# A change to a kernel

A Trainium2 kernel in raw Bass. Each change is traced through the code before it is run; then its result is given, and at the end why.

## The inputs

From the reference program:

~~~python
kernel_name = 'mk_dlrm_tower_d1_rec_r8_ae8b43'
~~~

The reference program's inputs, by name, type and shape:

~~~text
dense_ctx: float32 [512, 16]
ids: int32 [512, 39]
tbl_0: float32 [12500, 16]
tbl_1: float32 [12500, 16]
tbl_2: float32 [1000, 16]
tbl_3: float32 [1250, 16]
tbl_4: float32 [1250, 16]
tbl_5: float32 [1000, 16]
tbl_6: float32 [1250, 16]
tbl_7: float32 [125000, 16]
tbl_8: float32 [125000, 16]
tbl_9: float32 [1000, 16]
tbl_10: float32 [125000, 16]
tbl_11: float32 [125000, 16]
tbl_12: float32 [1250, 16]
tbl_13: float32 [125000, 16]
tbl_14: float32 [1250, 16]
tbl_15: float32 [1000, 16]
tbl_16: float32 [1250, 16]
tbl_17: float32 [12500, 16]
tbl_18: float32 [1000, 16]
tbl_19: float32 [12500, 16]
tbl_20: float32 [125000, 16]
tbl_21: float32 [1250, 16]
tbl_22: float32 [1250, 16]
tbl_23: float32 [12500, 16]
tbl_24: float32 [1000, 16]
tbl_25: float32 [1000, 16]
tbl_26: float32 [12500, 16]
tbl_27: float32 [1250, 16]
tbl_28: float32 [12500, 16]
tbl_29: float32 [125000, 16]
tbl_30: float32 [125000, 16]
tbl_31: float32 [12500, 16]
tbl_32: float32 [125000, 16]
tbl_33: float32 [125000, 16]
tbl_34: float32 [1250, 16]
tbl_35: float32 [12500, 16]
tbl_36: float32 [12500, 16]
tbl_37: float32 [1250, 16]
tbl_38: float32 [1000, 16]
W_top1: float32 [400, 512]
b_top1: float32 [512]
W_top2: float32 [512, 256]
b_top2: float32 [256]
W_top3: float32 [256, 1]
L0_rec_W0: float32 [128, 1521]
L0_rec_b0: float32 [128]
L0_rec_W1: float32 [128, 4992]
L0_rec_b1: float32 [128]
L0_rec_W2: float32 [128, 4992]
L0_rec_b2: float32 [128]
~~~

## The kernel

This version passes the check below. Parts that the changes do not touch are left out, as marked.

~~~python
from contextlib import ExitStack
import numpy as np
import concourse.bass as bass
from concourse import mybir
F32 = mybir.dt.float32
F32R = mybir.dt.float32r
I32 = mybir.dt.int32
ALU = mybir.AluOpType
ACT = mybir.ActivationFunctionType
AX_X = mybir.AxisListType.X
VOCABS = [12500, 12500, 1000, 1250, 1250, 1000, 1250, 125000, 125000, 1000, 125000, 125000, 1250,
          125000, 1250, 1000, 1250, 12500, 1000, 12500, 125000, 1250, 1250, 12500, 1000, 1000, 12500,
          1250, 12500, 125000, 125000, 12500, 125000, 125000, 1250, 12500, 12500, 1250, 1000]
B, FIELDS, D, H = 512, 39, 16, 128
CTX = 16
N1, N2 = 512, 256
COLS = B * D
CW = 512
CHUNKS = COLS // CW
CB = CW // D
HALF_CHUNKS = CHUNKS // 2
# ... lines 22 to 29 stand in the diff
QT = -(-SHIFTS // SPT)
QT_LAST = (SPT - 1) * FIELDS
# ... lines 32 to 34 left out
GF = 512 // H
GROUPS = -(-FIELDS // GF)
D_GROUPS = (1, 4, 6, 9)
A_GROUPS = (0, 2, 3, 5, 7, 8)
ND, NA = len(D_GROUPS), len(A_GROUPS)
D_RING, A_RING = 2, 3
# ... lines 41 to 44 left out
PART_AT = {HALF_CHUNKS: 0, CHUNKS - 1: 1}
FPG = 128 // CB
GATHERS = -(-FIELDS // FPG)
HALF_G = GATHERS // 2
LAST_G = CB * (FIELDS - FPG * (GATHERS - 1))
FPG0 = 128 // BLK_B
GATHERS0 = -(-FIELDS // FPG0)
X_ROWS0 = FIELDS + FPG0 * (GATHERS0 - 1)
# ... lines 53 to 78 stand in the diff
FIRST_DIAG_AT = {(0, 1): 1, (1, 1): 2, (1, 3): 3}
FIRST_PRODUCTS_AT = {(0, 2): 2, (0, 3): 3}
SECOND_PRODUCTS_AT = {(2, 2): (0,), (2, 3): (1, 2), (3, 0): (3, 4), (3, 1): (5, 6)}
WARM_UP = 8
GATHER_AT = ((0, 1), (0, 3), (1, 1), (1, 2), (1, 3), (2, 1), (2, 3), (3, 1), (3, 2), (3, 3))
# ... lines 84 to 86 left out
W2_FIRST = FIELDS - W2_STEP * (W2_LOADS - 1)
def fields_of(g):
    return range(g * GF, min(FIELDS, (g + 1) * GF))
D_FIELDS = [j for g in D_GROUPS for j in fields_of(g)]
D_ENDS = [sum(len(fields_of(g)) for g in D_GROUPS[:d + 1]) for d in range(ND)]
# ... lines 92 to 99 stand in the diff
assert all(len(fields_of(g)) == GF for g in A_GROUPS) and DUP == FPG * HALF_G and W2_FIRST > 0
assert len(GATHER_AT) == GATHERS and len(FIRST_GATHER_AT) == GATHERS + HALF_G
def build(nc, picks0, picks, tables, x_first, x_rows, w0a, w0b, w1, w2, biases, b1_row, ctx_in, wt1, wt1c, bt1, wt2, bt2, wt3,
          ident_in, mask_in, out):
    with ExitStack() as stack:
        def sb(name, shape, dt=F32):
            return stack.enter_context(nc.sbuf_tensor(name, shape, dt))
        def ps(name):
            return stack.enter_context(nc.psum_tensor(name, [128, 512], F32))
        def sem(name):
            return stack.enter_context(nc.semaphore(name))
# ... lines 111 to 125 left out
        bias2d = sb("bias2d", [128, 1])
        b1_rows = sb("b1_rows", [128, H])
        no_bias = sb("no_bias", [128, H])
        bt1_sb = sb("bt1_sb", [128, N1 // 128])
# ... lines 130 to 136 stand in the diff
        x1_hi = sb("x1_hi", [128, 2, CW], F32R)
        x1_lo = sb("x1_lo", [128, 2, CW], F32R)
        xt = sb("xt", [128, 2, BLKS, FIELDS])
# ... lines 140 to 149 stand in the diff
        y_sb = products[0:1, N1 // 128 + N2 // 128, :]
        wt1_sb = shifted[:, 0:3, :]
        wt2_sb = shifted[:, 3:5, :].rearrange("p a (t n) -> p (a t) n", n=N2)
        wt1c_sb, ctx_sb = shifted[0:CTX, 5, :], shifted[0:CTX, 6, :]
        quad_ps, g_ps = ps("quad_ps"), ps("g_ps")
        xt_ps, z3_ps = quad_ps[:, 0:BLKS * FIELDS], quad_ps[:, 256:512]
# ... lines 156 to 161 stand in the diff
        first_written = [sem(f"first_written{i}") for i in range(BLKS)]
        first_loaded = [sem(f"first_loaded{i}") for i in range(BLKS)]
        first_products, first_summed, first_diag = sem("first_products"), sem("first_summed"), sem("first_diag")
        gathered = [[sem(f"gathered_{half}{buf}") for buf in range(BUFS)] for half in ("first", "second")]
        written = [sem("written_first"), sem("written_second")]
        w0_loaded, late_loaded, small_loaded = sem("w0_loaded"), sem("late_loaded"), sem("small_loaded")
        w1_loaded = [sem(f"w1_loaded{part}") for part in range(3)]
        w0_ready, bias_ready = sem("w0_ready"), sem("bias_ready")
        w1_hi_ready, w1_lo_ready = sem("w1_hi_ready"), sem("w1_lo_ready")
        diag_set = sem("diag_set")
        x_loaded = [sem("x_loaded_first"), sem("x_loaded_second")]
        rows_loaded, rows_ready = sem("rows_loaded"), sem("rows_ready")
        products_ready, products_used = sem("products_ready"), sem("products_used")
# ... lines 175 to 186 stand in the diff
        out_written = sem("out_written")
        block = stack.enter_context(nc.Block())
        def buf_of(m):
# ... lines 190 to 195 stand in the diff
        def _(pool):
            def pick_rows(m, u):
                ids_now = ids_sb[:, bass.ds(m, 1), :].rearrange("p a g -> p (a g)")
                if not (isinstance(m, int) and m < 3):
# ... lines 200 to 203 left out
            def gather(m, u, g):
                parts, half, buf = 128 if g < GATHERS - 1 else LAST_G, g // HALF_G, buf_of(m)
                if g in (0, HALF_G):
                    if not (isinstance(m, int) and m < 3):
                        pool.wait_ge(written[half], 32 * (m - 1))
# ... lines 209 to 222 left out
            def add(n, i, k):
# ... lines 224 to 230 left out
                to = parts[:, i % 2, now:now + GF, :]
                if k >= ADDS - KEEP:
                    to = left[:, :, now:now + GF].rearrange("p h k -> p k h")
                nc.gpsimd.tensor_tensor(to, parts[:, i % 2, now:now + GF, :], parts[:, i % 2, more:more + GF, :],
                                        ALU.add).then_inc(pool_added, 1)
            def body(n, order=(), at=GATHER_AT):
                for i in range(BLKS):
                    for k in range(ADDS):
                        add(n, i, k)
                        for place, (m, u, g) in zip(at, order):
                            if place == (i, k):
                                gather(m, u, g)
# ... lines 243 to 266 left out
        def _(sp):
            def value(count):
                return count if isinstance(count, int) else sp.snap(sp.to_reg(count))
# ... lines 270 to 277 left out
            def load_first(i):
                sp.wait_ge(first_written[i], 48)
                cols = slice(128 * i, 128 * (i + 1))
                for s in range(SPT):
                    rows = slice(FIELDS * s, FIELDS * (s + 1))
# ... lines 283 to 287 left out
            def write_x(m, half):
                buf, there = buf_of(m), value(gathers_until(m))
                sp.wait_ge(gathered[half][buf], there)
                def write(row, g0, g1, parts):
                    dst = bass.AP(x_rows.tensor, m * XC + row * CW, [[D, parts], [FPG * CW, g1 - g0], [1, D]])
                    sp.dma_start(dst, emb[0:parts, buf, g0:g1, :]).then_inc(written[half], 16)
                if half == 0:
                    write(0, 0, HALF_G, 128)
                    write(FIELDS, 0, HALF_G, 128)
                else:
                    write(FPG * HALF_G, HALF_G, GATHERS - 1, 128)
                    write(FPG * (GATHERS - 1), GATHERS - 1, GATHERS, LAST_G)
            def load_x(m):
# ... lines 301 to 303 left out
                if isinstance(m, int) and m == 1:
                    sp.wait_ge(first_products, BLKS)
                    sp.wait_ge(transposed, BLKS)
                else:
                    before, multiplied = value(stored(m - 1)), value(QT * (m - 1))
                    sp.wait_ge(transposed, before)
                    sp.wait_ge(products_ready, multiplied)
                for half, (t0, t1) in enumerate(((0, FIRST_TILES), (FIRST_TILES, QT))):
                    for s in reversed(range(SPT)):
                        rows = slice(FIELDS * s, FIELDS * (s + 1))
                        src = bass.AP(x_rows.tensor, m * XC + (s * QT + t0) * CW, [[CW, FIELDS], [CW, t1 - t0], [1, CW]])
                        sp.dma_start(shifted[rows, t0:t1, :], src).then_inc(x_loaded[half], 16)
                        if half == 0 and s == SPT - 1:
                            for common in range(SPT):
# ... lines 318 to 331 stand in the diff
            sp.dma_start(ident[:, :], ident_in).then_inc(small_loaded, 16)
            sp.dma_start(mask[:, :], mask_in).then_inc(small_loaded, 16)
            sp.dma_start(b1_rows[:, :], b1_row.to_broadcast([128, H])).then_inc(small_loaded, 16)
# ... lines 335 to 341 left out
            write_x(2, 1)
            load_x(2)
            late = ((bt1_sb[:, :], bt1), (bt2_sb[:, :], bt2), (wt3_sb[:, :], wt3))
            for dst, src in late:
# ... lines 346 to 354 stand in the diff
                    write_x(n + 2, 1)
# ... lines 356 to 363 stand in the diff
            with sp.Fori(HALF_CHUNKS // 2, CHUNKS // 2 - 2) as h:
                for u in range(2):
                    body(2 * h + u, u)
            body(CHUNKS - 4, 0)
# ... lines 368 to 370 left out
            sp.wait_ge(products_ready, QT * (CHUNKS - 1))
            for dst, src in ((wt1_sb, wt1), (wt1c_sb, wt1c), (wt2_sb, wt2), (ctx_sb, ctx_in)):
                sp.dma_start(dst, src).then_inc(mlp_loaded, 16)
            sp.wait_ge(mlp_stored, N1 // 128 + N2 // 128 + 1)
            sp.dma_start(out, y_sb[:, :]).then_inc(out_written, 16)
            sp.wait_ge(out_written, 16)
        @block.vector
        def _(dve):
# ... lines 379 to 387 left out
            def multiply_first(i):
                dve.wait_ge(first_loaded[i], 32 * SPT)
                cols = slice(128 * i, 128 * (i + 1))
                rows = rows3[:, cols].unsqueeze(1).to_broadcast([PK, QT, 128])
                nc.vector.tensor_tensor(products[0:PK, :, cols], shifted[0:PK, :, cols], rows, ALU.mult
                                        ).then_inc(first_products, 1)
            def low_first(i):
                dve.wait_ge(x1_hi_ready, i + 1)
                cols = slice(128 * i, 128 * (i + 1))
                nc.vector.scalar_tensor_tensor(x1_lo[:, 0, cols], quad_ps[:, cols], bias_sb[:, 0:1],
                                               x1_hi[:, 0, cols].bitcast(F32), ALU.add, ALU.subtract
# ... lines 399 to 406 stand in the diff
                nc.vector.scalar_tensor_tensor(x1_lo[:, u, :], quad_ps[:, :], bias_sb[:, 0:1],
                                               x1_hi[:, u, :].bitcast(F32), ALU.add, ALU.subtract
# ... lines 409 to 412 left out
            def add_group(n, u, i, d):
                q = BLKS * n + i
                dve.wait_ge(d_filled, ND * q + d + 1)
                if d == 0:
                    if is_zero(n):
                        dve.wait_ge(xt_ready, i + 1)
                    elif i == 0:
                        dve.wait_ge(xt_ready, stored(n))
                    if not (isinstance(q, int) and q < 2):
                        dve.wait_ge(x2t_ready, q - 1)
                for at, j in enumerate(fields_of(D_GROUPS[d])):
# ... lines 424 to 428 left out
                    if k >= NDF - 2:
                        now = left[:, :, k % 2]
                        if k == NDF - 2 and not is_zero(q):
                            dve.wait_ge(x2t_ready, q)
                    nc.vector.scalar_tensor_tensor(now, d_ps[d % D_RING][:, H * at:H * (at + 1)], xt[:, u, i, j:j + 1],
                                                   before, ALU.mult, ALU.add).then_inc(vector_added, 1)
            def reduce_parts(n, i):
                q = BLKS * n + i
                dve.wait_ge(staged_ready, NA * (q + 1))
# ... lines 438 to 444 stand in the diff
                    for d in range(ND):
# ... lines 446 to 454 left out
                        if (i, d) in FIRST_PRODUCTS_AT:
# ... lines 456 to 470 stand in the diff
                        if last and (i, d) == BIAS_Z1_AT:
# ... lines 472 to 481 stand in the diff
                dve.wait_ge(w1_hi_ready, part + 1)
                nc.vector.tensor_tensor(w1_lo[:, j0:j1, :], w1_sb[:, j0:j1, :], w1_hi[:, j0:j1, :].bitcast(F32),
                                        ALU.subtract).then_inc(w1_lo_ready, 1)
# ... lines 485 to 497 left out
            diag_first(0)
# ... lines 499 to 515 stand in the diff
                pe.wait_ge(products_ready, QT * (m - 1) + t + 1)
                rows = PK if t < QT - 1 else QT_LAST
                nc.tensor.matmul(quad_ps[:, :], w0_sb[0:rows, t, :], products[0:rows, t, :],
                                 start=(t == 0), stop=(t == QT - 1)).then_inc(products_used, 1)
# ... lines 520 to 522 left out
            def transposes():
                for i in range(BLKS):
                    mm = transpose(xt_ps, i)
                mm.then_inc(transposed, 1)
            def layer0_first(i):
                pe.wait_ge(first_products, i + 1)
                cols = slice(128 * i, 128 * (i + 1))
                for t in range(QT):
                    rows = PK if t < QT - 1 else QT_LAST
                    mm = nc.tensor.matmul(quad_ps[:, cols], w0_sb[0:rows, t, :], products[0:rows, t, cols],
                                          start=(t == 0), stop=(t == QT - 1))
                mm.then_inc(first_summed, 1)
            def transpose_first(i):
                pe.wait_ge(first_loaded[i], 32 * SPT)
# ... lines 537 to 543 stand in the diff
                    d = D_GROUPS.index(g)
                    bank, filled = d_ps[d % D_RING], d_filled
                    if d >= D_RING:
                        pe.wait_ge(vector_added, NDF * q + D_ENDS[d - D_RING])
                    elif not is_zero(q):
                        pe.wait_ge(vector_added, NDF * (q - 1) + D_ENDS[ND - D_RING + d])
# ... lines 550 to 556 stand in the diff
                                            w[:, fields[0]:fields[-1] + 1, :].rearrange("p j h -> p (j h)"),
                                            start=start, stop=stop)
                if is_zero(q) and g in W1_PART_AT:
                    pe.wait_ge(w1_hi_ready, W1_PART_AT[g] + 1)
# ... lines 561 to 584 stand in the diff
                    pe.wait_ge(x1_lo_ready, i + 1)
# ... lines 586 to 608 stand in the diff
                    pe.wait_ge(z3_stored, part)
                for j in range(FIELDS):
                    mm = nc.tensor.matmul(z3_ps[:, 0:(c1 - c0) * CB], w2_sb[:, j, :],
                                          g_sb[:, j, c0 * CB - base:c1 * CB - base],
                                          start=(j == 0), stop=(j == FIELDS - 1))
                mm.then_inc(z3_ready, 1)
            def first_body():
                for i in range(BLKS):
                    for g in range(GROUPS):
# ... lines 618 to 625 stand in the diff
                            layer0(1, SECOND_L0_AT[i, g])
                        for ahead in FIRST_TRANSPOSE_AT.get((i, g), ()):
# ... lines 628 to 660 stand in the diff
            pe.wait_ge(small_loaded, 64)
# ... lines 662 to 667 left out
            pe.wait_ge(x1_hi_ready, stored(1))
# ... lines 669 to 672 left out
            body(HALF_CHUNKS, 0)
            body(HALF_CHUNKS + 1, 1)
            with pe.Fori(HALF_CHUNKS // 2 + 1, CHUNKS // 2 - 1) as h:
                for u in range(2):
# ... lines 677 to 683 stand in the diff
            def mlp1(mt, rows):
                cols = slice(128 * mt, 128 * (mt + 1))
                return nc.tensor.matmul(banks[mt][:, :], wt1_sb[:, rows, cols], z[:, rows, :],
# ... lines 687 to 704 stand in the diff
            for mt in range(N1 // 128):
                mlp1(mt, 2).then_inc(mlp_ready, 1)
            for mt in range(N2 // 128):
# ... lines 708 to 714 stand in the diff
                pe.wait_ge(mlp_stored, N1 // 128 + kt + 1)
                mm = nc.tensor.matmul(g_ps[0:1, :], wt3_sb[:, kt:kt + 1], h2[:, kt, :],
                                      start=(kt == 0), stop=(kt == N2 // 128 - 1))
            mm.then_inc(mlp_ready, 1)
        @block.scalar
        def _(act):
# ... lines 721 to 729 left out
            def store_xt_first(i):
                act.wait_ge(transposed, FIRST_BATCHES[i])
                nc.scalar.copy(xt[:, 0, i, :], rows_ps[:, FIELDS * i:FIELDS * (i + 1)]).then_inc(xt_ready, 1)
            def store_xt(n, u):
                act.wait_ge(transposed, stored(n))
                if not (isinstance(n, int) and n < 2):
                    act.wait_ge(vector_added, NDF * BLKS * (n - 1))
# ... lines 737 to 744 stand in the diff
                if isinstance(m, int) and m == 1:
# ... lines 746 to 751 stand in the diff
                act.wait_ge(a_filled, NA * q + a + 1)
                if a == 0:
                    if i == 0 and not is_zero(n):
                        act.wait_ge(xt_ready, stored(n))
                    if not (isinstance(q, int) and q < 2):
                        act.wait_ge(x2t_ready, q - 1)
                for at, j in enumerate(fields_of(A_GROUPS[a])):
                    last = nc.scalar.activation(parts[:, i % 2, 2 + GF * a + at, :],
# ... lines 760 to 774 stand in the diff
                nc.scalar.activation(z[:, 2, cols], z3_ps[:, 0:cols.stop - cols.start], ACT.Identity, bias=bias2d[:, :]
                                     ).then_inc(z3_stored, 1)
            def first_body():
                for i in range(BLKS):
                    for a in range(NA):
# ... lines 780 to 784 left out
                        if (i, a) == SECOND_ROWS_AT:
# ... lines 786 to 816 stand in the diff
            def split_w1(part):
                j0, j1 = W1_PARTS[part], W1_PARTS[part + 1]
                act.wait_ge(w1_loaded[part], 16)
                nc.scalar.copy(w1_hi[:, j0:j1, :], w1_sb[:, j0:j1, :]).then_inc(w1_hi_ready, 1)
# ... lines 821 to 825 left out
            for i in range(BLKS):
                last = nc.scalar.copy(diag[:, i, :, FIELDS], mask[:, :])
            last.then_inc(diag_set, 1)
# ... lines 829 to 837 left out
            act.wait_ge(bias_ready, 1)
# ... lines 839 to 866 stand in the diff
def kernel(**inputs):
    import concourse.bacc as bacc
    from concourse.bass_utils import run_bass_kernel_spmd
    a = {k: np.asarray(v) for k, v in inputs.items()}
# ... lines 871 to 873 left out
    first = np.zeros(GATHERS * FPG, np.int32)
# ... lines 875 to 887 left out
    s = QT * np.arange(SPT)[:, None, None] + np.arange(QT)[None, None, :]
    k = (j + s) % FIELDS
    j = np.broadcast_to(j, k.shape)
    w0a = w0[:, j, k].transpose(1, 2, 3, 0).reshape(PK, QT, H)
# ... lines 892 to 898 stand in the diff
        "biases": np.stack([a[f"L0_rec_b{i}"] for i in range(3)], axis=1),
# ... lines 900 to 917 left out
~~~

## The check

Each version is built for the chip and then run in the instruction-level simulator with its race detector on. The run must end, and the outputs must be finite and agree with the reference within bounds. A version can fail by a data race, a semaphore race, a deadlock, NaN or inf, wrong values, a read of memory that it has not written, or a refusal by the build. The simulator fills memory that was never written with NaN and refuses most reads of bytes that still belong to an earlier tile.

## Change 1, to the kernel above

~~~diff
--- before.py
+++ after.py
@@ -22,8 +22,9 @@
 HB = B // 2
 BLK_B = 128 // D
 BLKS = CW // 128
-PAIRS = BLKS // 2
-HALF_B = BLK_B // 2
+TILES = 4
+TILE_P = 128 // TILES
+TILE_B = BLK_B // TILES
 SHIFTS = FIELDS // 2 + 1
 SPT = 128 // FIELDS
 PK = SPT * FIELDS
@@ -53,26 +54,20 @@
 LAST_G0 = BLK_B * (FIELDS - FPG0 * (GATHERS0 - 1))
 PICKS0, PICKS = BLKS * GATHERS0 + GATHERS0, CHUNKS * GATHERS + GATHERS
 BUFS = 2
-L0_AT = {(1, 7): 0, (1, 9): 1, (2, 1): 2, (2, 3): 3, (2, 5): 4, (2, 8): 5, (3, 0): 6}
-PART_L0_AT = {(1, 8): 0, (2, 0): 1, (2, 2): 2, (2, 5): 3, (2, 8): 4, (3, 0): 5, (3, 2): 6}
-LATE_L0_AT = {(1, 7): 0, (2, 0): 1, (2, 1): 2, (2, 3): 3, (2, 5): 4, (3, 0): 5, (3, 2): 6}
-TRANSPOSE_AT, STORE_XT_AT = (1, 3), (1, 2)
+L0_AT = {(1, 8): 0, (2, 0): 1, (2, 1): 2, (2, 3): 3, (2, 6): 4, (2, 9): 5, (3, 1): 6}
+TRANSPOSE_AT, STORE_XT_AT = (1, 4), (1, 3)
 LAYER2_AT, STORE_Z3_AT = (1, 6), (1, 3)
-G_AT, STORE_G_AT = (3, 3), {(3, 3): 0, (3, 4): 1}
-LAST_G_AT, STORE_LAST_G_AT = (1, 0), {(1, 0): 1, (1, 1): 0}
-REDUCE_AT, FIRST_REDUCE_AT = 1, 2
-HIGH_X1_AT, LOW_X1_AT, SUM_X1_AT, BIAS_Z1_AT = (3, 0), (3, 1), (0, 0), (1, 2)
-PART_HIGH_X1_AT, PART_LOW_X1_AT = (3, 2), (3, 2)
-LATE_HIGH_X1_AT, LATE_LOW_X1_AT = (3, 2), (3, 2)
-PRODUCTS_AT = {(0, 3): (0,), (1, 0): (1,), (1, 2): (2,), (1, 3): (3,), (2, 0): (4, 5), (2, 2): (6,)}
-LATE_PRODUCTS_AT = {(1, 0): (0,), (1, 2): (1, 2), (1, 3): (3,), (2, 0): (4,), (2, 2): (5,), (2, 3): (6,)}
+G_AT, STORE_G_AT, VECTOR_STORE_G_AT = (1, 0), {(0, 5): 3, (1, 0): 1}, {(0, 3): (2, 0)}
+BEHIND_G = (1, 2)
+STORE_Z2_AT = (1, 4)
+REDUCE_AT, FIRST_REDUCE_AT = 0, 2
+HIGH_X1_AT, LOW_X1_AT, SUM_X1_AT, BIAS_Z1_AT = (3, 1), (3, 2), (0, 0), (1, 2)
+PRODUCTS_AT = {(1, 1): (0,), (1, 2): (1, 2), (1, 3): (3,), (2, 0): (4,), (2, 1): (5,), (2, 2): (6,)}
 FIRST_TILES = 4
-ROWS_AT, LATE_ROWS_AT = (0, 5), (1, 0)
-LATE = (1,)
+ROWS_AT = (1, 1)
 FIRST_TRANSPOSE_AT, FIRST_STORE_XT_AT = {(0, 4): (1,), (1, 4): (2, 3)}, {(0, 2): (1,), (1, 2): (2, 3)}
 FIRST_BATCHES = (1, 2, 4, 4)
 FIRST_L0_AT, FIRST_HIGH_X1_AT = 5, 3
-FIRST_G_AT, FIRST_STORE_G_AT = (3, 8), (3, 5)
 SECOND_TRANSPOSE_AT, SECOND_STORE_XT_AT, SECOND_ROWS_AT = (2, 7), (2, 5), (2, 4)
 SECOND_L0_AT = {(3, 1): 0, (3, 2): 1, (3, 3): 2, (3, 4): 3, (3, 5): 4, (3, 6): 5, (3, 7): 6}
 SECOND_HIGH_X1_AT, FIRST_SUM_X1_AT = (3, 4), (2, 1)
@@ -92,8 +87,6 @@
 NDF = len(D_FIELDS)
 W1_PARTS = (0, 3 * GF, 6 * GF, FIELDS)
 W1_PART_AT = {0: 0, 3: 1, 6: 2}
-def is_late(n):
-    return isinstance(n, int) and n in LATE
 def is_zero(count):
     return isinstance(count, int) and count == 0
 assert ADDS == 2 * KEEP and ND % D_RING == 0 and NA * BLKS % A_RING == 0 and sorted(D_GROUPS + A_GROUPS) == list(range(GROUPS))
@@ -130,7 +123,7 @@
         bt2_sb = sb("bt2_sb", [128, N2 // 128])
         wt3_sb = sb("wt3_sb", [128, N2 // 128])
         ident = sb("ident", [FIELDS, FIELDS])
-        mask = sb("mask", [128, HALF_B])
+        mask = sb("mask", [128, TILE_B])
         shifted = sb("shifted", [128, QT, CW])
         rows3 = sb("rows3", [PK, CW])
         products = sb("products", [128, QT, CW])
@@ -140,10 +133,10 @@
         parts = sb("parts", [128, 2, 2 + NA * GF, H])
         left = sb("left", [128, H, PARTS_LEFT])
         x2t = sb("x2t", [128, BLKS, H])
-        diag = sb("diag", [128, BLKS, HALF_B, FIELDS + 1])
-        g_sb = sb("g_sb", [128, FIELDS, HB])
+        diag = sb("diag", [128, BLKS, TILE_B, FIELDS + 1])
+        g_sb = sb("g_sb", [128, FIELDS + 1, HB])
         z = sb("z", [128, 3, B])
-        w1_sb = g_sb[:, :, 0:H]
+        w1_sb = g_sb[:, 0:FIELDS, 0:H]
         w0b_sb = g_sb[0:PK, 0:QT, H:2 * H]
         h1 = products[:, 0:N1 // 128, :]
         h2 = products[:, N1 // 128:N1 // 128 + N2 // 128, :]
@@ -156,6 +149,7 @@
         rows_ps = ps("rows_ps")
         d_ps = [ps(f"d_ps{r}") for r in range(D_RING)]
         a_ps = [ps(f"a_ps{r}") for r in range(A_RING)]
+        g_banks = [g_ps, quad_ps, rows_ps, a_ps[1]]
         ids0_loaded, ids_loaded = sem("ids0_loaded"), sem("ids_loaded")
         rows_picked, first_picked = sem("rows_picked"), sem("first_picked")
         first_gathered = [sem(f"first_gathered{i}") for i in range(BLKS)]
@@ -175,12 +169,13 @@
         x1_hi_ready, x1_lo_ready = sem("x1_hi_ready"), sem("x1_lo_ready")
         z1_summed, z1_biased = sem("z1_summed"), sem("z1_biased")
         transposed, xt_ready = sem("transposed"), sem("xt_ready")
-        diag_copied = [sem("diag_copied_first"), sem("diag_copied_second")]
+        diag_copied = sem("diag_copied")
         d_filled, a_filled = sem("d_filled"), sem("a_filled")
         vector_added, pool_added = sem("vector_added"), sem("pool_added")
         staged_ready = sem("staged_ready")
         x2t_ready = sem("x2t_ready")
-        g_ready, g_stored = sem("g_ready"), sem("g_stored")
+        g_ready, g_stored, vector_stored = sem("g_ready"), sem("g_stored"), sem("vector_stored")
+        z2_ready = sem("z2_ready")
         z3_ready, z3_stored = sem("z3_ready"), sem("z3_stored")
         mlp_ready, mlp_stored = sem("mlp_ready"), sem("mlp_stored")
         mlp_loaded = sem("mlp_loaded")
@@ -190,6 +185,11 @@
             return 0 if isinstance(m, int) and m == 1 else 1
         def gathers_until(m):
             return 16 * HALF_G * (1 if isinstance(m, int) and m < 2 else m - 1)
+        def g_made(r):
+            return g_banks[r][:, 0:BLKS * TILE_B * (FIELDS + 1)].rearrange("p (i b j) -> p j i b", i=BLKS, b=TILE_B)
+        def g_kept(n, r):
+            kept = g_sb[:, :, n * CB % HB:n * CB % HB + CB]
+            return kept.rearrange("p j (i r b) -> p j i r b", i=BLKS, r=TILES)[:, :, :, r, :]
         def stored(m):
             return m + BLKS
         @block.gpsimd
@@ -318,14 +318,13 @@
                                 rows = slice(FIELDS * common, FIELDS * (common + 1))
                                 src = bass.AP(x_rows.tensor, m * XC, [[CW, FIELDS], [1, CW]])
                                 sp.dma_start(rows3[rows, :], src).then_inc(rows_loaded, 16)
-            def copy_diag(n, u, pair):
-                transposed_now, taken_before = value(stored(n)), value(PAIRS * (n - 1) + pair + 1)
+            def copy_diag(n, u):
+                transposed_now, taken_before = value(stored(n)), value(n)
                 sp.wait_ge(xt_ready, transposed_now)
                 sp.wait_ge(g_ready, taken_before)
-                blks = slice(2 * pair, 2 * pair + 2)
                 for b in range(BLK_B):
                     rows = slice(D * b, D * (b + 1))
-                    sp.dma_start(diag[rows, blks, b % HALF_B, 0:FIELDS], xt[rows, u, blks, :]).then_inc(diag_copied[pair], 16)
+                    sp.dma_start(diag[rows, :, b % TILE_B, 0:FIELDS], xt[rows, u, :, :]).then_inc(diag_copied, 16)
             sp.dma_start(picks0_sb[:, :], picks0).then_inc(ids0_loaded, 16)
             sp.dma_start(picks_sb[:, :], picks).then_inc(ids_loaded, 16)
             sp.dma_start(bias_sb[:, :], biases).then_inc(small_loaded, 16)
@@ -346,9 +345,10 @@
                 sp.dma_start(dst, src).then_inc(late_loaded, 16)
             def load_w2(j, count):
                 sp.dma_start(w2_sb[:, bass.ds(j, count), :], w2[:, bass.ds(j, count), :]).then_inc(late_loaded, 16)
-            def body(n, u, w2_at=None, loading=True, writing=True):
-                copy_diag(n, u, 0)
-                copy_diag(n, u, 1)
+            def body(n, u, w2_at=None, loading=True, writing=True, first=False):
+                copy_diag(n, u)
+                if first:
+                    write_x(n + 2, 0)
                 if w2_at is not None:
                     load_w2(*w2_at)
                 if loading:
@@ -356,8 +356,7 @@
                     load_x(n + 2)
                 if writing:
                     write_x(n + 3, 0)
-            write_x(3, 0)
-            body(1, 1, (0, W2_FIRST))
+            body(1, 1, (0, W2_FIRST), first=True)
             with sp.Fori(1, HALF_CHUNKS // 2) as h:
                 for u in range(2):
                     body(2 * h + u, u, ((2 * h + u) * W2_STEP - (2 * W2_STEP - W2_FIRST), W2_STEP))
@@ -399,8 +398,8 @@
                                                ).then_inc(x1_lo_ready, 1)
             def diag_first(i):
                 dve.wait_ge(xt_ready, FIRST_BATCHES[i])
-                x = rows_ps[:, FIELDS * i:FIELDS * (i + 1)].unsqueeze(1).to_broadcast([128, HALF_B, FIELDS])
-                at = mask[:, :].unsqueeze(2).to_broadcast([128, HALF_B, FIELDS])
+                x = rows_ps[:, FIELDS * i:FIELDS * (i + 1)].unsqueeze(1).to_broadcast([128, TILE_B, FIELDS])
+                at = mask[:, :].unsqueeze(2).to_broadcast([128, TILE_B, FIELDS])
                 nc.vector.tensor_tensor(diag[:, i, :, 0:FIELDS], x, at, ALU.mult).then_inc(first_diag, 1)
             def low_x1(n, u):
                 dve.wait_ge(x1_hi_ready, stored(n))
@@ -438,7 +437,7 @@
                 dve.wait_ge(vector_added, NDF * (q + 1))
                 dve.wait_ge(pool_added, ADDS * (q + 1))
                 if not is_zero(n):
-                    dve.wait_ge(g_ready, PAIRS * (n - 1) + i // 2 + 1)
+                    dve.wait_ge(g_ready, n)
                 nc.vector.tensor_reduce(x2t[:, i, :], left[:, :, :], AX_X, ALU.add).then_inc(x2t_ready, 1)
             def first_body():
                 for i in range(BLKS):
@@ -456,15 +455,16 @@
                             multiply_first(FIRST_PRODUCTS_AT[i, d])
                         for t in SECOND_PRODUCTS_AT.get((i, d), ()):
                             multiply_l0(1, t)
+            def store_g(n, r):
+                dve.wait_ge(g_ready, n + 1)
+                if n == HALF_CHUNKS:
+                    dve.wait_ge(z2_ready, 1)
+                nc.vector.tensor_copy(g_kept(n, r), g_made(r)).then_inc(vector_stored, 1)
             def body(n, u, last=False):
-                late = is_late(n)
-                low_x1_at = (PART_LOW_X1_AT if isinstance(n, int) and n in PART_AT else
-                             LATE_LOW_X1_AT if late else LOW_X1_AT)
-                products_at = LATE_PRODUCTS_AT if late else PRODUCTS_AT
                 for i in range(BLKS):
                     for d in range(ND):
                         add_group(n, u, i, d)
-                        if d == (FIRST_REDUCE_AT if i == 0 and isinstance(n, int) and n == 1 else REDUCE_AT):
+                        if d == (FIRST_REDUCE_AT if i == 0 and n == 1 else REDUCE_AT):
                             reduce_parts(n - (i == 0), (i - 1) % BLKS)
                         if (i, d) == SUM_X1_AT:
                             sum_x1(n)
@@ -472,10 +472,12 @@
                             dve.wait_ge(z1_summed, CHUNKS)
                             nc.vector.tensor_scalar(z[:, 0, :], z[:, 0, :], bias0d[:, :], None, ALU.add
                                                     ).then_inc(z1_biased, 1)
-                        if (i, d) == low_x1_at and not last:
+                        for r in VECTOR_STORE_G_AT.get((i, d), ()):
+                            store_g(n - 1, r)
+                        if (i, d) == LOW_X1_AT and not last:
                             low_x1(n + 1, 1 - u)
                         if not last:
-                            for t in products_at.get((i, d), ()):
+                            for t in PRODUCTS_AT.get((i, d), ()):
                                 multiply_l0(n + 1, t)
             def split_w1(part):
                 j0, j1 = W1_PARTS[part], W1_PARTS[part + 1]
@@ -499,17 +501,17 @@
             first_body()
             low_x1(1, 1)
             body(1, 1)
-            with dve.Fori(1, HALF_CHUNKS // 2) as h:
-                for u in range(2):
-                    body(2 * h + u, u)
+            for n in range(2, HALF_CHUNKS):
+                body(n, n % 2)
             body(HALF_CHUNKS, 0)
             body(HALF_CHUNKS + 1, 1)
-            with dve.Fori(HALF_CHUNKS // 2 + 1, CHUNKS // 2 - 1) as h:
-                for u in range(2):
-                    body(2 * h + u, u)
+            for n in range(HALF_CHUNKS + 2, CHUNKS - 2):
+                body(n, n % 2)
             body(CHUNKS - 2, 0)
             body(CHUNKS - 1, 1, last=True)
             reduce_parts(CHUNKS - 1, BLKS - 1)
+            for r in (2, 0):
+                store_g(CHUNKS - 1, r)
         @block.tensor
         def _(pe):
             def layer0(m, t):
@@ -537,7 +539,7 @@
                 if i in FIRST_BATCHES:
                     pe.wait_ge(first_diag, i)
                 transpose(rows_ps, i).then_inc(transposed, 1)
-            def layer1(n, u, i, g, transposing=False, starting=False, ending=False, g_of=None):
+            def layer1(n, u, i, g, transposing=False, starting=False, ending=False, making_g=False):
                 q = BLKS * n + i
                 fields = fields_of(g)
                 if g in D_GROUPS:
@@ -550,7 +552,9 @@
                 else:
                     a = A_GROUPS.index(g)
                     bank, filled = a_ps[(NA * i + a) % A_RING], a_filled
-                    if a >= A_RING or not is_zero(q):
+                    if (i, g) == BEHIND_G and not is_zero(n):
+                        pe.wait_ge(g_stored, 2 * n - 1)
+                    elif a >= A_RING or not is_zero(q):
                         pe.wait_ge(staged_ready, NA * q + a - A_RING + 1)
                 def multiply(x, w, start=False, stop=False):
                     return nc.tensor.matmul(bank[:, 0:H * len(fields)], x[:, u, 128 * i:128 * (i + 1)],
@@ -561,24 +565,24 @@
                 multiply(x1_hi, w1_hi, start=True)
                 if is_zero(q) and g in W1_PART_AT:
                     pe.wait_ge(w1_lo_ready, W1_PART_AT[g] + 1)
-                elif g_of:
-                    if is_zero(g_of[0]):
-                        pe.wait_ge(first_diag, 2 * g_of[1] + 2)
+                elif making_g:
+                    if isinstance(n, int) and n == 1:
+                        pe.wait_ge(first_diag, BLKS)
                     else:
-                        pe.wait_ge(diag_copied[g_of[1]], 16 * BLK_B * g_of[0])
+                        pe.wait_ge(diag_copied, 16 * BLK_B * (n - 1))
                 elif transposing:
                     pe.wait_ge(rows_loaded, 16 * SPT * (n + 1))
                 elif starting:
                     pe.wait_ge(xt_ready, stored(n + 1))
                 multiply(x1_hi, w1_lo)
-                if g_of:
-                    if not is_zero(PAIRS * g_of[0] + g_of[1]):
-                        pe.wait_ge(g_stored, 2 * (PAIRS * g_of[0] + g_of[1]))
+                if making_g:
+                    if not (isinstance(n, int) and n == 1):
+                        pe.wait_ge(vector_stored, 2 * (n - 1))
                 elif transposing:
                     if is_zero(n):
                         pe.wait_ge(z1_summed, 1)
                     else:
-                        pe.wait_ge(g_stored, 2 * PAIRS * n - 1)
+                        pe.wait_ge(g_stored, 2 * n)
                 elif ending:
                     pe.wait_ge(x1_hi_ready, i + 2 if is_zero(n) and i < BLKS - 1 else stored(n + 1))
                 elif is_zero(n) and g == 0:
@@ -586,23 +590,27 @@
                 elif i == 0 and g == 0:
                     pe.wait_ge(x1_lo_ready, stored(n))
                 multiply(x1_lo, w1_hi, stop=True).then_inc(filled, 1)
-            def g_pair(n, pair):
-                for i in (2 * pair, 2 * pair + 1):
-                    for r in range(2):
-                        rows = slice(64 * r, 64 * r + 64)
-                        bank = g_ps if r == 0 else rows_ps if pair == 0 else quad_ps
-                        at = HALF_B * (FIELDS + 1) * (i % 2)
-                        if i == 2 * pair and r == 0:
-                            pe.wait_ge(x2t_ready, BLKS * n + 2 * pair + 2)
-                        elif i == 2 * pair and pair == 1 and not (isinstance(n, int) and n == CHUNKS - 1):
+            def make_g(n):
+                for i in range(BLKS):
+                    for r in range(TILES):
+                        rows, at = slice(TILE_P * r, TILE_P * (r + 1)), TILE_B * (FIELDS + 1) * i
+                        if i == 0 and r == 0:
+                            pe.wait_ge(x2t_ready, BLKS * (n + 1))
+                        elif i == 0 and r == 1 and not (isinstance(n, int) and n == CHUNKS - 1):
                             pe.wait_ge(z1_summed, n + 2)
-                        mm = nc.tensor.matmul(bank[:, at:at + HALF_B * (FIELDS + 1)], x2t[rows, i, :],
+                        elif i == 0 and r == 3:
+                            if isinstance(n, int) and n == CHUNKS - 1:
+                                pe.wait_ge(staged_ready, NA * BLKS * CHUNKS)
+                            else:
+                                pe.wait_ge(staged_ready, NA * BLKS * (n + 1) + NA - 1)
+                        mm = nc.tensor.matmul(g_banks[r][:, at:at + TILE_B * (FIELDS + 1)], x2t[rows, i, :],
                                               diag[rows, i, :, :].rearrange("p b j -> p (b j)"), start=True, stop=True)
                 mm.then_inc(g_ready, 1)
             def layer2(part):
                 c0, c1 = PARTS[part]
                 base = 0 if c0 < HALF_CHUNKS else HB
-                pe.wait_ge(g_stored, 2 * PAIRS * c1)
+                pe.wait_ge(g_stored, 2 * c1)
+                pe.wait_ge(vector_stored, 2 * c1)
                 if part == 0:
                     pe.wait_ge(late_loaded, 16 * (3 + W2_LOADS))
                 else:
@@ -618,8 +626,7 @@
                         transposing = (i, g) == SECOND_TRANSPOSE_AT
                         starting = SECOND_L0_AT.get((i, g)) == 0
                         ending = i < BLKS - 1 and g == GROUPS - 2
-                        g_of = (0, 0) if (i, g) == FIRST_G_AT else None
-                        layer1(0, 0, i, g, transposing, starting, ending, g_of)
+                        layer1(0, 0, i, g, transposing, starting, ending)
                         if transposing:
                             transposes()
                         if (i, g) in SECOND_L0_AT:
@@ -628,33 +635,28 @@
                             transpose_first(ahead)
                         if i < BLKS - 1 and g == FIRST_L0_AT:
                             layer0_first(i + 1)
-                        if g_of:
-                            g_pair(*g_of)
             def body(n, u, last=False):
                 part = PART_AT.get(n) if isinstance(n, int) else None
-                late = is_late(n)
-                l0_at = LATE_L0_AT if late else PART_L0_AT if part is not None else L0_AT
                 for i in range(BLKS):
                     for g in range(GROUPS):
                         transposing = not last and (i, g) == TRANSPOSE_AT
-                        starting = not last and l0_at.get((i, g)) == 0
+                        starting = not last and L0_AT.get((i, g)) == 0
                         ending = not last and (i, g) == (BLKS - 1, GROUPS - 2)
-                        g_of = (n, 0) if (i, g) == G_AT else (n - 1, 1) if (i, g) == LAST_G_AT else None
                         if part is not None and (i, g) == LAYER2_AT:
                             if not last:
                                 pe.wait_ge(xt_ready, stored(n + 1))
                             else:
-                                pe.wait_ge(g_stored, 2 * PAIRS * n - 1)
+                                pe.wait_ge(g_stored, 2 * n)
                             layer2(part)
-                        layer1(n, u, i, g, transposing, starting, ending, g_of)
+                        layer1(n, u, i, g, transposing, starting, ending, (i, g) == G_AT)
                         if transposing:
                             transposes()
-                        if not last and (i, g) in l0_at:
-                            if part is not None and l0_at[i, g] == 0:
+                        if not last and (i, g) in L0_AT:
+                            if part is not None and L0_AT[i, g] == 0:
                                 pe.wait_ge(z3_stored, part + 1)
-                            layer0(n + 1, l0_at[i, g])
-                        if g_of:
-                            g_pair(*g_of)
+                            layer0(n + 1, L0_AT[i, g])
+                        if (i, g) == G_AT:
+                            make_g(n - 1)
             pe.wait_ge(w1_loaded[0], 16)
             for _ in range(WARM_UP):
                 nc.tensor.matmul(g_ps[:, :], w1_sb[:, 0, :], w1_sb[:, 0:GF, :], start=True, stop=True)
@@ -677,7 +679,7 @@
                     body(2 * h + u, u)
             body(CHUNKS - 2, 0)
             body(CHUNKS - 1, 1, last=True)
-            banks = [rows_ps, d_ps[0], d_ps[1], a_ps[0]]
+            banks = [d_ps[0], d_ps[1], a_ps[0], a_ps[2]]
             last_q = BLKS * CHUNKS - 1
             pe.wait_ge(mlp_loaded, 16 * 4)
             pe.wait_ge(z1_biased, 1)
@@ -687,18 +689,17 @@
                                         start=False, stop=(rows == 2))
             for mt in range(N1 // 128):
                 if mt == 0:
-                    pe.wait_ge(g_stored, 2 * (PAIRS * CHUNKS - 1))
-                elif mt == 1:
                     pe.wait_ge(vector_added, NDF * (last_q + 1))
-                elif mt == 3:
+                elif mt == 2:
                     pe.wait_ge(staged_ready, NA * (last_q + 1))
                 nc.tensor.matmul(banks[mt][:, :], wt1c_sb[:, 128 * mt:128 * (mt + 1)], ctx_sb[:, :],
                                  start=True, stop=False)
                 mlp1(mt, 0)
-            pe.wait_ge(diag_copied[1], 16 * BLK_B * (CHUNKS - 1))
-            g_pair(CHUNKS - 1, 1)
+            pe.wait_ge(diag_copied, 16 * BLK_B * (CHUNKS - 1))
+            pe.wait_ge(vector_stored, 2 * (CHUNKS - 1))
+            make_g(CHUNKS - 1)
             layer2(2)
-            pe.wait_ge(g_stored, 2 * PAIRS * CHUNKS)
+            pe.wait_ge(z2_ready, 2)
             for mt in range(N1 // 128):
                 mlp1(mt, 1)
             pe.wait_ge(z3_stored, 3)
@@ -708,7 +709,7 @@
                 for kt in range(N1 // 128):
                     if mt == 0:
                         pe.wait_ge(mlp_stored, kt + 1)
-                    mm = nc.tensor.matmul(a_ps[1 + mt][:, :], wt2_sb[:, kt, 128 * mt:128 * (mt + 1)], h1[:, kt, :],
+                    mm = nc.tensor.matmul((a_ps[1], rows_ps)[mt][:, :], wt2_sb[:, kt, 128 * mt:128 * (mt + 1)], h1[:, kt, :],
                                           start=(kt == 0), stop=(kt == N1 // 128 - 1))
                 mm.then_inc(mlp_ready, 1)
             for kt in range(N2 // 128):
@@ -737,8 +738,7 @@
                     if isinstance(n, int) and n == 2:
                         act.wait_ge(first_diag, BLKS)
                     else:
-                        act.wait_ge(diag_copied[0], 16 * BLK_B * (n - 2))
-                        act.wait_ge(diag_copied[1], 16 * BLK_B * (n - 2))
+                        act.wait_ge(diag_copied, 16 * BLK_B * (n - 2))
                 nc.scalar.copy(xt[:, u, :, :], xt_ps.rearrange("p (i j) -> p i j", j=FIELDS)).then_inc(xt_ready, 1)
             def store_rows(m):
                 act.wait_ge(rows_loaded, 16 * SPT * m)
@@ -746,6 +746,7 @@
                     act.wait_ge(first_diag, BLKS)
                 else:
                     act.wait_ge(products_ready, QT * (m - 1))
+                    act.wait_ge(vector_stored, 2 * (m - 1) - 1)
                 nc.scalar.copy(rows_ps[0:PK, :], rows3[:, :]).then_inc(rows_ready, 1)
             def stage(n, u, i, a):
                 q = BLKS * n + i
@@ -760,15 +761,14 @@
                                                 a_ps[(NA * i + a) % A_RING][:, H * at:H * (at + 1)],
                                                 ACT.Copy, scale=xt[:, u, i, j:j + 1])
                 last.then_inc(staged_ready, 1)
-            def store_g(n, pair, r, half):
-                col = n * CB + 2 * pair * BLK_B
-                act.wait_ge(g_ready, PAIRS * n + pair + 1)
-                bank = g_ps if r == 0 else rows_ps if pair == 0 else quad_ps
-                g = bank[:, 0:2 * HALF_B * (FIELDS + 1)].rearrange("p (i b j) -> p j i b", i=2, b=HALF_B)
-                to = g_sb[:, :, bass.ds(col - half * HB, 2 * BLK_B)].rearrange("p j (i r b) -> p j i r b", i=2, r=2)
-                nc.scalar.copy(to[:, :, :, r, :], g[:, 0:FIELDS, :, :])
-                z2 = z[:, 1, bass.ds(col, 2 * BLK_B)].rearrange("p (i r b) -> p i r b", i=2, r=2)
-                nc.scalar.copy(z2[:, :, r, :], g[:, FIELDS, :, :]).then_inc(g_stored, 1)
+            def store_g(n, r):
+                act.wait_ge(g_ready, n + 1)
+                if n == 0:
+                    act.wait_ge(w1_lo_ready, 3)
+                nc.scalar.copy(g_kept(n, r), g_made(r)).then_inc(g_stored, 1)
+            def store_z2(half):
+                act.wait_ge(vector_stored, 2 * HALF_CHUNKS * (half + 1))
+                nc.scalar.copy(z[:, 1, HB * half:HB * (half + 1)], g_sb[:, FIELDS, :]).then_inc(z2_ready, 1)
             def store_z3(part):
                 cols = slice(PARTS[part][0] * CB, PARTS[part][1] * CB)
                 act.wait_ge(z3_ready, part + 1)
@@ -786,31 +786,25 @@
                             store_rows(1)
                         if (i, a) == SECOND_STORE_XT_AT:
                             store_xt(1, 1)
-                        if (i, a) == FIRST_STORE_G_AT:
-                            act.wait_ge(w1_lo_ready, 3)
-                            store_g(0, 0, 0, 0)
-                            store_g(0, 0, 1, 0)
                         if (i, a) == SECOND_HIGH_X1_AT:
                             high_x1(1, 1)
-            def body(n, u, half, last=False, half_before=None):
+            def body(n, u, last=False):
                 part = PART_AT.get(n) if isinstance(n, int) else None
-                late = is_late(n)
-                high_x1_at = PART_HIGH_X1_AT if part is not None else LATE_HIGH_X1_AT if late else HIGH_X1_AT
                 for i in range(BLKS):
                     for a in range(NA):
                         stage(n, u, i, a)
-                        if (i, a) == (LATE_ROWS_AT if late else ROWS_AT) and not last:
+                        if (i, a) == ROWS_AT and not last:
                             store_rows(n + 1)
                         if part is not None and (i, a) == STORE_Z3_AT:
                             store_z3(part)
                         if (i, a) == STORE_XT_AT and not last:
                             store_xt(n + 1, 1 - u)
-                        if (i, a) == high_x1_at and not last:
+                        if (i, a) == HIGH_X1_AT and not last:
                             high_x1(n + 1, 1 - u)
-                        if (i, a) in STORE_LAST_G_AT:
-                            store_g(n - 1, 1, STORE_LAST_G_AT[i, a], half if half_before is None else half_before)
                         if (i, a) in STORE_G_AT:
-                            store_g(n, 0, STORE_G_AT[i, a], half)
+                            store_g(n - 1, STORE_G_AT[i, a])
+                        if n == HALF_CHUNKS and (i, a) == STORE_Z2_AT:
+                            store_z2(0)
             def load_w1(part):
                 j0, j1 = W1_PARTS[part], W1_PARTS[part + 1]
                 nc.scalar.dma_start(w1_sb[:, j0:j1, :], w1[:, j0:j1, :]).then_inc(w1_loaded[part], 16)
@@ -839,28 +833,20 @@
             high_first(0)
             split_w1(2)
             first_body()
-            body(1, 1, 0)
-            with act.Fori(1, HALF_CHUNKS // 2) as h:
-                for u in range(2):
-                    body(2 * h + u, u, 0)
-            body(HALF_CHUNKS, 0, 1, half_before=0)
-            body(HALF_CHUNKS + 1, 1, 1)
-            with act.Fori(HALF_CHUNKS // 2 + 1, CHUNKS // 2 - 1) as h:
-                for u in range(2):
-                    body(2 * h + u, u, 1)
-            body(CHUNKS - 2, 0, 1)
-            body(CHUNKS - 1, 1, 1, last=True)
-            store_g(CHUNKS - 1, 1, 0, 1)
-            store_g(CHUNKS - 1, 1, 1, 1)
+            for n in range(1, CHUNKS):
+                body(n, n % 2, last=n == CHUNKS - 1)
+            for r in (3, 1):
+                store_g(CHUNKS - 1, r)
+            store_z2(1)
             store_z3(2)
-            banks = [rows_ps, d_ps[0], d_ps[1], a_ps[0]]
+            banks = [d_ps[0], d_ps[1], a_ps[0], a_ps[2]]
             for mt in range(N1 // 128):
                 act.wait_ge(mlp_ready, mt + 1)
                 nc.scalar.activation(h1[:, mt, :], banks[mt][:, :], ACT.Relu, bias=bt1_sb[:, mt:mt + 1]
                                      ).then_inc(mlp_stored, 1)
             for mt in range(N2 // 128):
                 act.wait_ge(mlp_ready, N1 // 128 + mt + 1)
-                nc.scalar.activation(h2[:, mt, :], a_ps[1 + mt][:, :], ACT.Relu, bias=bt2_sb[:, mt:mt + 1]
+                nc.scalar.activation(h2[:, mt, :], (a_ps[1], rows_ps)[mt][:, :], ACT.Relu, bias=bt2_sb[:, mt:mt + 1]
                                      ).then_inc(mlp_stored, 1)
             act.wait_ge(mlp_ready, N1 // 128 + N2 // 128 + 1)
             nc.scalar.copy(y_sb[:, :], g_ps[0:1, :]).then_inc(mlp_stored, 1)
@@ -892,7 +878,7 @@
     w0b = w0[:, k, j].transpose(1, 2, 3, 0).reshape(PK, QT, H).copy()
     w0b[:FIELDS, 0] = 0
     by_j = lambda w: w.reshape(H, FIELDS, H).transpose(2, 1, 0)
-    mask = (np.arange(128)[:, None] // D % HALF_B == np.arange(HALF_B)[None, :]).astype(np.float32)
+    mask = (np.arange(128)[:, None] // D % TILE_B == np.arange(TILE_B)[None, :]).astype(np.float32)
     arrays = {
         "picks0": picks0, "picks": picks, "tables": tables, "w0a": w0a, "w0b": w0b,
         "w1": by_j(a["L0_rec_W1"]), "w2": by_j(a["L0_rec_W2"]),
~~~

### Trace

1. Diff hunks in order:
 - Constants: TILES=4, TILE_P=32, TILE_B=2 replace the pairs and halves. The schedule tables move and the LATE variants go.
 - `mask` becomes [128,2], `diag` [128,4,2,40], `g_sb` [128,40,256]. `w1_sb` takes j 0..38.
 - `g_banks` = g_ps, quad_ps, rows_ps, a_ps[1]. Semaphores: one `diag_copied`, new `vector_stored` and `z2_ready`. Helpers `g_made`, `g_kept`.
 - SP: `copy_diag` covers a whole chunk, and `write_x(3, 0)` moves inside body(1).
 - DVE: `diag_first` shapes, the `reduce_parts` wait, new `store_g`, unrolled loops.
 - PE: `layer1` waits, `make_g`, `layer2` waits, MLP banks.
 - ACT: `store_xt` and `store_rows` waits, `store_g`, `store_z2`, unrolled loops, tail.
 - Host: the mask array.

2. Shapes. B=512, CHUNKS=16, CB=32, HB=256, BLKS=4, GROUPS=10, NA=6. One product writes 2*40=80 columns, so a bank holds 4*80=320 fp32, within 512. `g_made` reads (i b j) as j,i,b. `g_kept` splits 32 columns as i=4, r=4, b=2, and both sides are [128,40,4,2]. Batch b of a block sits on partitions 16b..16b+15. Tile r covers b=2r and 2r+1, slot `b % TILE_B`, and the mask agrees. Net space: `diag` shrinks from 2560 to 1280 bytes, `g_sb` grows by 1024. No shape fault appears.

3. Do two row tiles write one bank? Tile r writes only `g_banks[r]`, four different banks, so the Trainium skill's PSUM rule on row tiles sharing a bank is kept.

4. quad_ps (r=1). In body n, `make_g(n-1)` waits `z1_summed` >= n+1, which `sum_x1(n)` gives at (0,0). The next writer is `transposes` at (1,4), behind `g_stored` >= 2n. ACT stores r=3, then r=1, so 2n means r=1 of chunk n-1 is stored. For n=1 the values are 2 and 2; for n=8, 9 and 16. Ordered.

5. rows_ps (r=2). Chunk n's products have read it before PE passes `layer0(n, 6)` in body n-1. ACT's next write waits `vector_stored` >= 2(m-1)-1 with m=n+1, which is 2n-1: the r=2 store, first in `(2, 0)`. Ordered.

6. a_ps[1] (r=3). (0,a=4) uses bank 4%3=1, and `make_g(n-1)` waits `staged_ready` >= 24n+5, exactly that stage. Its next user is (1,a=1), index 7%3=1, group 2, which is BEHIND_G. It waits `g_stored` >= 2n-1, the r=3 store. g_ps (r=0) is behind `vector_stored` >= 2(n-1). These close.

7. `diag_copied`. Each chunk adds 8*16=128 from chunk 1 on. `make_g(n-1)` waits 128(n-1). `copy_diag(n)` issues only after `g_ready` >= n, hence after that wait was met, so no later copy can fill the count. n=1 uses `first_diag` >= 4. ACT's `store_xt(n+1)` waits 128(n-1), the copy that read the xt buffer it replaces.

8. Can the schedule hang? In body n ACT stops after stage (0,5) and DVE after (0,3), each for `g_ready` >= n. PE needs x2t_ready 4n (DVE, after (0,0), or (0,2) for n=1), z1_summed n+1 (DVE, (0,0)) and staged 24n+5 (ACT, (0,4)). All come earlier in their streams. `reduce_parts(n, 0)` waits `g_ready` >= n after DVE's (1,0), with PE's `make_g` straight after the fill at (1,0). SP's moved `write_x(3, 0)` waits on `g_ready` 1. On the printed gather order pool needs it only at a later gather, though the order lists themselves are left out. No cycle is found.

9. g_sb reuse. Chunk 0 overwrites w1's bytes. ACT waits `w1_lo_ready` 3, and DVE waits on `g_ready`, which PE reaches after its own `w1_lo_ready` waits. Chunk 8 reuses columns 0..31: PE runs `layer2(0)` in body 8 before `make_g(8)` in body 9, and DVE waits `z2_ready` 1.

10. `store_z2(0)` in body 8, after (1,4), reads all of `g_sb[:, FIELDS, :]`. DVE wrote r=2 and 0; `vector_stored` >= 16 covers those. ACT itself wrote r=3 and 1, and no direct wait on `g_stored` stands there. Is there another? `store_xt(9, ...)` at (1,3) waits `transposed` >= 13. PE gives that only after `g_stored` >= 16, so ACT's own writes have completed. Closed by that roundabout route.

11. `store_z2(1)` in the tail. ACT runs `for r in (3, 1): store_g(CHUNKS - 1, r)` and then `store_z2(1)`. The last store writes `g_kept(15, 1)`, j=39 included, in columns 224..255. `store_z2` waits only `act.wait_ge(vector_stored, 2 * HALF_CHUNKS * (half + 1))`, which is 32, then reads columns 0..255 of row 39. DVE's increments 31 and 32 follow `g_ready` 16 and its own copies, and no DVE instruction there waits on `g_stored`. So 32 can be reached before ACT's two copies have finished.

12. Does ACT's own queue order the read after the write? The Trainium skill calls the ScalarE queue FIFO, but on VectorE it reports that the pipe flush does not make a same-engine read after write safe without a semaphore, and it reports the same stale read for a ScalarE result used by the next ScalarE op. The kernel acts accordingly: `stage` makes ACT wait `xt_ready`, which ACT's own `store_xt` raises, and `reduce_parts` makes DVE wait its own `vector_added`. At the tail no `transposed` wait intervenes, since body(15) is last and has no `store_xt`. PE's later `layer2(2)` wait on `g_stored` 32 is on PE and does not hold ACT. The r=1 write and the z2 read of the same SBUF bytes are unordered, and the r=3 write likewise.

13. Remaining places. MLP banks d_ps, a_ps[0] and a_ps[2] are behind `vector_added` and `staged_ready`; a_ps[1] and rows_ps are reused after PE's 32/32 waits. `make_g(15)` overlaps old z3 columns of quad_ps, but `store_z3(1)` precedes ACT's last stage, on which PE waits.

14. Weighing: banks, counts and schedule hold. The one open pair is ACT's last `store_g` copies against `store_z2(1)`, both on ACT, with a wait that names only DVE's share. It is missing on every schedule, so the race detector should be expected to report a data race on `g_sb` near the end.

Verdict before the run: it fails with a data race (chance of passing: 12 in 100).

### Result

The version deadlocked.

~~~text
DeadlockException: Deadlock detected!
simulate(): machine quiescent with 6 timeline(s) still parked — deadlock:
  Core 0: ACT waits for PE, PE waits for ACT.
  The program has branches, so an instruction said to be still to come may never run.
  Core 0: ACT is stuck at I-8618 (Activation, kernel.py:775): z3_ready (Sem159) is 0 and must be >= 1. PE I-5882 (Matmult, kernel.py:619) would add 1, but comes 40 instructions after I-5842, where PE is stuck; 2 more instructions would add to it.
  Core 0: PE is stuck at I-5842 (EventSemaphore, just before kernel.py:619): xt_ready (Sem147) is 12 and must be >= 13. ACT I-8622 (TensorCopy, kernel.py:742) would add 1, but comes 2 instructions after I-8618, where ACT is stuck; 6 more instructions would add to it.
  Core 0: PL is stuck at I-9706 (FusedRegOps, just before kernel.py:234): staged_ready (Sem153) is 202 and must be >= 203. ACT I-8627 (Activation, kernel.py:760) would add 1, but comes 6 instructions after I-8618, where ACT is stuck; 181 more instructions would add to it.
  Core 0: SP is stuck at I-9761 (FusedRegOps, just before kernel.py:293): gathered_second1 (Sem122) is 688 and must be >= 720. PL I-330 (DMACopy, kernel.py:213) adds 16 on each pass of its loop, and PL is stuck in that loop at I-9706; 19 more instructions would add to it.
  Core 0: DVE is stuck at I-3168 (EventSemaphore, just before kernel.py:432): d_filled (Sem149) is 134 and must be >= 135. PE I-5886 (Matmult, kernel.py:560) would add 1, but comes 43 instructions after I-5842, where PE is stuck; 89 more instructions would add to it.
~~~

## Trying a fix

ACT waits in `store_z3` for z3_ready >= 1; PE waits for xt_ready >= 13 before `layer2(0)`. In body(8), PE takes xt_ready = `stored(9)` = 13 first because `xt_ps` and `z3_ps` share `quad_ps`. ACT's staged_ready 202 = 24*8 + 6 + 4 places it just after stage (1, 3). The change moved `STORE_XT_AT` from (1, 2) to (1, 3), level with `STORE_Z3_AT`, and `body` tests the latter first. With PE's order kept, a repair must run `store_xt(9)` before `store_z3(0)`. Swapping the branches keeps the new slot and PE's bank guard. Step 11 separately found that `store_z2(1)` lacks completion of ACT's last copies into `g_sb`; a wait on `g_stored` mends that too.

~~~diff
--- before.py
+++ after.py
@@ -769,4 +769,5 @@
             def store_z2(half):
                 act.wait_ge(vector_stored, 2 * HALF_CHUNKS * (half + 1))
+                act.wait_ge(g_stored, 2 * HALF_CHUNKS * (half + 1))
                 nc.scalar.copy(z[:, 1, HB * half:HB * (half + 1)], g_sb[:, FIELDS, :]).then_inc(z2_ready, 1)
             def store_z3(part):
@@ -796,8 +797,8 @@
                         if (i, a) == ROWS_AT and not last:
                             store_rows(n + 1)
+                        if (i, a) == STORE_XT_AT and not last:
+                            store_xt(n + 1, 1 - u)
                         if part is not None and (i, a) == STORE_Z3_AT:
                             store_z3(part)
-                        if (i, a) == STORE_XT_AT and not last:
-                            store_xt(n + 1, 1 - u)
                         if (i, a) == HIGH_X1_AT and not last:
                             high_x1(n + 1, 1 - u)
~~~

PE's transposes at (1, 4) precede `layer2(0)`, so ACT can raise xt_ready to 13, PE can raise z3_ready, and `store_z3(0)` follows. Stage (1, 3) needs only group 5, already filled. The added `g_stored` waits ask for 16 and 32 after ACT's own copies have been issued, so they add no cycle. The risk is a second fault in the bodies from 8 onward or in the tail, which the deadlock kept from running. Chance of passing: 84 in 100.

The patched version passed the check.

The run confirms that the cycle in body 8 is gone and that nothing behind it fails the check; the patched version was not run on a chip. The swap cures the deadlock, keeps the slot (1, 3) and gives up no part of the change. The added `g_stored` wait was not tested alone, so the race is not proven by a run. For half 0 it repeats an order that `store_xt(9, ...)` already had.

## Why change 1 failed

An engine's stream stops at an unmet wait, so what stands behind it never runs; this comes from the code and the message. Before the change, slot (1, 2) put `store_xt` ahead of `store_z3` whatever the order of the two tests. The Trainium skill's page on hangs lists unsatisfiable semaphore waits as a cause, so a chip would hang too.

The trace in hindsight. Step 8 went wrong. It asked "Can the schedule hang?" but followed only the waits around `make_g`, `reduce_parts` and `write_x`, and closed with "No cycle is found". The waits special to body 8, ACT's on `z3_ready` and PE's on `xt_ready` ahead of `layer2(part)`, were never followed.

Step 10 came closest: it put `store_xt(9, ...)` "at (1,3)" and relied on its wait for `transposed` >= 13. It assumed that ACT reaches that call, without looking at which test comes first in that slot. Step 13 mentions `store_z3(1)` only for a bank. Step 14's "banks, counts and schedule hold" repeats the error of step 8, and the verdict therefore named a data race where the run deadlocked.

The race in steps 11 and 12 was never reached by the failing version, since the deadlock in body 8 comes before the tail. Its reading of the code holds: the failing `store_z2(1)` has no `g_stored` wait. The patched version has one, so the pass does not show what the check would have said of that gap.

To carry over. When a schedule table moves a step onto a slot that another step already holds, read the order of the `if` tests within that slot, and check in each special iteration that no step waits for something another engine makes only after the step queued behind it.
